# A change to a kernel

A Trainium2 kernel in raw Bass. Each change is traced through the code before it is run; then its result is given, and at the end why.

## The inputs

From the reference program:

~~~python
kernel_name = 'mk_flamingo_gated_d4_seqx_r8_2ff7d9'
~~~

The reference program's inputs, by name, type and shape:

~~~text
x: float32 [4, 512, 128]
ctx_1024: float32 [4, 154, 128]
mask_BxSxS2_bf0: bool [4, 512, 154]
g_xattn: float32 [4]
g_ffn: float32 [4]
L0_xattn_ln1_g: float32 [128]
L0_xattn_ln1_b: float32 [128]
L0_xattn_ln2_g: float32 [128]
L0_xattn_ln2_b: float32 [128]
L0_xattn_Wq: float32 [128, 1024]
L0_xattn_Wkv: float32 [128, 2048]
L0_xattn_Wo: float32 [1024, 128]
L0_ffn_gate_w: float32 [8, 128]
L0_ffn_gate_b: float32 [8]
L0_ffn_expert_bias: float32 [8]
L0_ffn_w1: float32 [8, 128, 512]
L0_ffn_b1: float32 [8, 512]
L0_ffn_w2: float32 [8, 512, 128]
L0_ffn_b2: float32 [8, 128]
L1_xattn_Wq: float32 [128, 128]
L1_xattn_bq: float32 [128]
L1_xattn_Wk: float32 [128, 128]
L1_xattn_bk: float32 [128]
L1_xattn_Wv: float32 [128, 128]
L1_xattn_bv: float32 [128]
L1_ffn_in_proj_w: float32 [384, 128]
L1_ffn_in_proj_b: float32 [384]
L1_ffn_out_w: float32 [128, 128]
L1_ffn_out_b: float32 [128]
L1_ffn_ln1_g: float32 [128]
L1_ffn_ln1_b: float32 [128]
L1_ffn_router_w: float32 [8, 128]
L1_ffn_router_b: float32 [8]
L1_ffn_w1: float32 [8, 128, 128]
L1_ffn_b1: float32 [8, 128]
L1_ffn_w2: float32 [8, 128, 128]
L1_ffn_b2: float32 [8, 128]
L1_ffn_ln2_g: float32 [128]
L1_ffn_ln2_b: float32 [128]
L2_xattn_Wq: float32 [128, 128]
L2_xattn_bq: float32 [128]
L2_xattn_Wk: float32 [128, 128]
L2_xattn_bk: float32 [128]
L2_xattn_Wv: float32 [128, 128]
L2_xattn_bv: float32 [128]
L2_xattn_Wo: float32 [128, 128]
L2_xattn_bo: float32 [128]
L2_ffn_w1_w: float32 [512, 128]
L2_ffn_w1_s: float32 [512]
L2_ffn_w2_w: float32 [512, 128]
L2_ffn_w2_s: float32 [512]
L2_ffn_h1_w: float32 [512, 512]
L2_ffn_h1_s: float32 [512]
L2_ffn_h2_w: float32 [512, 512]
L2_ffn_h2_s: float32 [512]
L2_ffn_w3_w: float32 [128, 512]
L2_ffn_w3_s: float32 [128]
L3_xattn_qkv_w: float32 [384, 128]
L3_xattn_qkv_b: float32 [384]
L3_xattn_sa_out_w: float32 [128, 128]
L3_xattn_sa_out_b: float32 [128]
L3_xattn_in_proj_w: float32 [384, 128]
L3_xattn_in_proj_b: float32 [384]
L3_xattn_mha_out_w: float32 [128, 128]
L3_xattn_mha_out_b: float32 [128]
L3_xattn_lin1_w: float32 [512, 128]
L3_xattn_lin1_b: float32 [512]
L3_xattn_lin2_w: float32 [128, 512]
L3_xattn_lin2_b: float32 [128]
L3_xattn_ln1_g: float32 [128]
L3_xattn_ln1_b: float32 [128]
L3_xattn_ln2_g: float32 [128]
L3_xattn_ln2_b: float32 [128]
L3_xattn_ln3_g: float32 [128]
L3_xattn_ln3_b: float32 [128]
L3_ffn_sim_matrix: float32 [128, 16]
L3_ffn_gates: float32 [16]
L3_ffn_q_proj: float32 [16, 128, 64]
L3_ffn_k_proj: float32 [16, 128, 64]
L3_ffn_v_proj: float32 [16, 128, 64]
L3_ffn_o_proj: float32 [16, 64, 128]
~~~

## The kernel

This version passes the check below. Parts that the changes do not touch are left out, as marked.

~~~python
from contextlib import ExitStack
import numpy as np
import concourse.bass as bass
from concourse import mybir
ALU = mybir.AluOpType
ACT = mybir.ActivationFunctionType
F32 = mybir.dt.float32
BF16 = mybir.dt.bfloat16
U8 = mybir.dt.uint8
U16 = mybir.dt.uint16
AX_X = mybir.AxisListType.X
P = 128
BATCH, SEQ, CTX = 4, 512, 154
TOKENS = BATCH * SEQ
TILES = TOKENS // P
QT = SEQ // P
CTX_ROWS = BATCH * CTX
CTX_TILES = -(-CTX_ROWS // P)
CTX_LAST = CTX_ROWS - (CTX_TILES - 1) * P
CTX_REST = CTX - P
BANK = 512
# ... lines 22 to 25 left out
PAIRS = H0 // 2
KEYS0 = SEQ + CTX
KT0 = -(-KEYS0 // P)
EXPERTS, FF = 8, 512
# ... lines 30 to 38 left out
HALF, TERMS = SEQ // 2, 12
# ... lines 40 to 101 left out
    at, out = 0, {}
# ... lines 103 to 106 left out
def constants():
# ... lines 108 to 112 left out
        own = row % WIDE // d == head % per_group
# ... lines 114 to 126 left out
    b["four_eyes"][0:CTX_REST] = np.tile(np.eye(CTX_REST, dtype=np.float32), (1, 4))
    one = np.zeros((P, E3, P), np.float32)
    two = np.zeros((P, E3 // 2, P), np.float32)
    for part in range(3):
# ... lines 131 to 137 left out
SUBS = BATCH * PAIRS * 2 * QT
UNITS = SUBS // 4
GROUPS0 = BATCH * PAIRS
# ... lines 141 to 155 left out
class Kernel:
# ... lines 157 to 178 left out
    def mark(self, name, *key, n=1):
        of = self.family(name)
        self.count[of] = self.count.get(of, 0) + n
        self.times[name] = self.times.get(name, 0) + n
        key = key or (self.times[name],)
        assert self.counting != ((name, *key) in self.value_of), (name, key)
        self.value_of[(name, *key)] = self.count[of]
        return self.s[of]
    def at(self, name, *key):
        return self.s[self.family(name)], 1 if self.counting else self.value_of[(name, *key)]
# ... lines 189 to 191 left out
    def bank(self, pe, k, *event, n=1):
        old = {}
        for i in range(k, k + n):
            if i in self.freed:
                old[self.freed[i]] = True
            self.freed[i] = event
        for name, *key in old:
            pe.wait_ge(*self.at(name, *key))
        return self.psum[:, k * BANK:(k + n) * BANK]
    def bank_of(self, k, width=BANK):
        return self.psum[:, k * BANK:k * BANK + width]
    def sb(self, name, shape, dt=F32):
        return self.ctx.enter_context(self.nc.sbuf_tensor(name, shape, dt))
    def place(self, *shape, dt=F32):
        n = int(np.prod(shape))
        words = n if dt == F32 else -(-n // 2)
        ap = self.work[:, self.work_at:self.work_at + words]
        self.work_at += words
        assert self.work_at <= self.work_words, self.work_at
        if dt != F32:
            ap = ap.bitcast(dt)
        if len(shape) == 2:
            return ap.rearrange("p (a b) -> p a b", a=shape[0])
        if len(shape) == 3:
            return ap.rearrange("p (a b c) -> p a b c", a=shape[0], b=shape[1])
        if len(shape) == 4:
            return ap.rearrange("p (a b c d) -> p a b c d", a=shape[0], b=shape[1], c=shape[2])
        return ap
    def rows_of(self, t, n=QT):
        return slice(QT * t, QT * t + n)
    def cols_of(self, b):
        return slice(b * SEQ, (b + 1) * SEQ)
    def memory(self, const_widths, const_b_widths):
# ... lines 225 to 228 left out
        self.xt = self.sb("xt", [P, TOKENS])
        self.context = self.sb("context", [P, BATCH, 2 * CTX])
        self.room = self.sb("norm_room", [P, 3 * BATCH, ROOM * QT])
        self.pair = self.sb("split", [P, 2, BANK], BF16)
        self.scratch = self.sb("scratch", [P, 4, P])
        self.gates = self.sb("gates", [P, 8])
        self.minus_half = self.sb("minus_half", [P, TILES])
        self.half = self.sb("half", [P, TILES])
# ... lines 237 to 242 stand in the diff
        self.const_b = self.sb("const_b", [P, sum(const_b_widths.values())], BF16)
        rows_at, self.rows_n = _offsets(ROWS)
        self.rows = self.sb("rows", [P, self.rows_n])
# ... lines 246 to 259 left out
        self.ctxn, self.whole = self.place(CTX_TILES, P), self.place(CTX_ROWS)
# ... lines 261 to 263 left out
        self.ctxn_t = self.sb("ctxn_t", [P, CTX_ROWS])
# ... lines 265 to 271 left out
    def load_weights(self, sp, k):
        out, src = self.weight_plan[k]
        sp.dma_start(out, src).then_inc(self.mark(f"dma_weights{k}", n=16), 16)
    def loads(self, sp):
        d, mark = self.dram, self.mark
# ... lines 277 to 283 left out
        sp.dma_start(self.ctx_rows[0:CTX_LAST, full, :], d["ctx"][full * P:CTX_ROWS, :]).then_inc(mark("dma_ctx", n=16), 16)
        self.load_weights(sp, 0)
# ... lines 286 to 293 stand in the diff
    def moments(self, ve, key, src, room, n=QT, r=P):
        stats, mv, var, _ = self.norm_room(room, n)
        for t in range(n):
            i = ve.bn_stats(stats[0:r, t, :], src[0:r, t, :])
# ... lines 298 to 302 left out
    def power(self, po, key, room, n=QT, r=P):
        _, _, var, rstd = self.norm_room(room, n)
        po.wait_ge(*self.at("variance", *key))
        po.tensor_tensor(rstd[0:r, :], var[0:r, :], self.minus_half[0:r, 0:n], ALU.pow).then_inc(self.mark("deviation", *key))
    def scale(self, ve, key, src, dst, room, n=QT, r=P, gain=None, bias=None):
        _, mv, _, rstd = self.norm_room(room, n)
# ... lines 309 to 327 left out
    def turn(self, pe, key, src, bank, norm=None, rows=P):
        if norm is not None:
            pe.wait_ge(*self.at("normed", *norm))
        ps = self.bank(pe, bank, "columns", *key)
        for j in range(src.shape[1]):
            i = pe.transpose(ps[:, j * P:j * P + rows], src[0:rows, j, :], self.eye[0:rows, 0:rows])
        i.then_inc(self.mark("turned", *key))
    def turned(self, ac, key, dst, bank, width=SEQ, scale=None, shift=None):
        ac.wait_ge(*self.at("turned", *key))
        if scale is None:
            ac.activation(dst, self.bank_of(bank, width), ACT.Copy).then_inc(self.mark("columns", *key))
        else:
            ac.activation(dst, self.bank_of(bank, width), ACT.Identity, bias=shift, scale=scale).then_inc(self.mark("columns", *key))
    def follow_turn(self, pe, stage, b, bank=7):
        self.turn(pe, ("follow", stage, b), self.xn[:, self.rows_of(b), :], bank, ("follow", stage, b))
    def follow_turned(self, ac, stage, b, bank=7):
        self.turned(ac, ("follow", stage, b), self.xt[:, self.cols_of(b)], bank)
    def columns(self, eng, stage, b):
        eng.wait_ge(*self.at("columns", "follow", stage, b))
    def products(self, pe, out, left, right, start, stop):
        for n, (a, b) in enumerate(((0, 0), (0, 1), (1, 0))):
            m = pe.matmul(out, left(a), right(b), start=start and n == 0, stop=stop and n == 2)
        return m
    def add_to_x(self, ve, t, psum, gate, row, factor=None, op=ALU.add):
# ... lines 352 to 358 left out
    def one_hot_of_max(self, ve, values, down, top, key, hot, best):
        wide = list(values.shape)
        places = down.unsqueeze(1).to_broadcast(wide)
        ve.wait_ge(*self.own("ve", ve.tensor_reduce(top, values, AX_X, ALU.max)))
        ve.wait_ge(*self.own("ve", ve.tensor_tensor(hot, values, top.unsqueeze(2).to_broadcast(wide), ALU.is_equal)))
        ve.wait_ge(*self.own("ve", ve.tensor_tensor(key, hot, places, ALU.mult)))
        ve.wait_ge(*self.own("ve", ve.tensor_reduce(best, key, AX_X, ALU.max)))
        return ve.tensor_tensor(hot, places, best.unsqueeze(2).to_broadcast(wide), ALU.is_equal)
    def token_products(self, pe, key, bank, weights, n):
        ps = self.bank(pe, bank, "logits", *key)
# ... lines 369 to 371 left out
    def turn_small(self, pe, key, src, n, banks):
        for b in range(BATCH):
            ps = self.bank(pe, banks[b], "small_columns", *key, b)
# ... lines 375 to 377 left out
    def turned_small(self, ac, key, out, n, banks):
        for b in range(BATCH):
            ac.wait_ge(*self.at("small_turned", *key, b))
            ac.activation(out[0:n, self.cols_of(b)], self.bank_of(banks[b])[0:n, :], ACT.Copy).then_inc(self.mark("small_columns", *key, b))
    def image_memory(self):
# ... lines 383 to 389 stand in the diff
        self.inverse = [self.place(4) for _ in range(2)]
# ... lines 391 to 396 stand in the diff
    def image_chores(self, i):
        out = []
        if 5 <= i < 20:
            out.append((("once", "once_scale", "again", "again_scale", "columns")[(i - 5) % 5], (i - 5) // 5 + 1))
        late = i - 8 * PAIRS - 7 - 6
        if late >= 0 and late % (8 * PAIRS) in (1, 2, 4) and late // (8 * PAIRS) < BATCH - 1:
            out.append(({1: "measure", 2: "scale", 4: "follow"}[late % (8 * PAIRS)], late // (8 * PAIRS)))
        return out
    def image_late(self, i):
        late = i - 8 * PAIRS - 7
        if late >= 0 and late % (8 * PAIRS) in (0, 2, 4, 6):
            return late // (8 * PAIRS), late % (8 * PAIRS) // 2
        return None
    def image_steps(self):
# ... lines 411 to 416 stand in the diff
        w = self.w[0]
        pe.wait_ge(*self.at("dma_const", 16))
# ... lines 419 to 421 left out
        self.turn(pe, ("ctxn", 0), self.ctxn[:, 0:QT, :], 1)
# ... lines 423 to 426 left out
        for part in range(4):
            self.image_project_pe(pe, 0, part)
# ... lines 429 to 438 stand in the diff
                                         self.spread[back % 2][:, j, :, :].rearrange("p h d -> p (h d)"), self.eye)
                    t.then_inc(self.mark("spread_turned"))
            if 2 <= i < SUBS + 2:
# ... lines 442 to 447 left out
            if self.image_late(i):
                b, t = self.image_late(i)
                pe.wait_ge(*self.at("mixed", 2 * PAIRS * (b + 1)))
                self.bank(pe, 7, "x0", QT * b + t + 1)
                for p in range(PAIRS):
                    m = pe.matmul(self.side[:, 0:P], self.mixed[:, p, t * P:(t + 1) * P], w["wo"][:, p * P:(p + 1) * P],
                                  start=p == 0, stop=p == PAIRS - 1)
                m.then_inc(self.mark("brought"))
# ... lines 456 to 485 stand in the diff
        qt = 2 * (u % 2) + j
# ... lines 487 to 496 left out
    def image_turn_pe(self, pe, i):
# ... lines 498 to 504 stand in the diff
                m = pe.transpose(ps[0:rows, c:c + P], prob[:, t * P:t * P + rows], self.eye)
            m.then_inc(self.mark("turned_a" if bank == 4 else "turned_b"))
# ... lines 507 to 521 stand in the diff
        x, xn = self.x, self.xn
        ve.memset(self.bank_b, 0.0).then_inc(self.mark("clean"))
        ve.wait_ge(*self.at("dma_x0", 16))
        self.moments(ve, ("in", 0, 0), x[:, 0:QT, :], self.in_room(0, 0))
        self.scale(ve, ("in", 0, 0), x[:, 0:QT, :], xn[:, 0:QT, :], self.in_room(0, 0))
        ve.wait_ge(*self.at("normed", "in", 0, 0))
        self.moments(ve, ("in", 0, 1), xn[:, 0:QT, :], self.in_room(0, 1))
        self.scale(ve, ("in", 0, 1), xn[:, 0:QT, :], xn[:, 0:QT, :], self.in_room(0, 1))
        ve.wait_ge(*self.at("dma_ctx", 32))
        a, z = slice(0, QT), slice(QT, QT + 1)
        self.moments(ve, ("ctx", 0), self.ctx_rows[:, a, :], self.ctx_room[0])
# ... lines 533 to 554 stand in the diff
            if 2 <= i < SUBS + 2:
                u, _, _, _, h, j = self.image_sub(i - 2)
                if u >= 2:
# ... lines 558 to 564 stand in the diff
                    ve.wait_ge(*self.at(f"dma_x{b}", 16))
                    self.moments(ve, ("in", b, 0), x[:, rows, :], self.in_room(b, 0))
                elif what == "once_scale":
                    self.scale(ve, ("in", b, 0), x[:, rows, :], xn[:, rows, :], self.in_room(b, 0))
                elif what == "again":
# ... lines 570 to 577 left out
            if self.image_late(i):
                b, t = self.image_late(i)
                if (b, t) == (0, 0):
                    ve.wait_ge(*self.at("gates", 1))
                ve.wait_ge(*self.at("brought", QT * b + t + 1))
# ... lines 583 to 589 stand in the diff
                q = self.q[n % 2]
                ve.wait_ge(*self.at("q_high", 2 * n + 1 + h))
                ve.scalar_tensor_tensor(q[other, h, :], side[own, 0:SEQ], D0 ** -0.5, q[own, h, :], ALU.mult,
                                        ALU.subtract).then_inc(self.mark("q_low"))
            else:
                k, c0, width = self.k[n % 2], (0, SEQ)[part - 1], (SEQ, CTX)[part - 1]
                if part == 1:
                    ve.wait_ge(*self.at("k_high", 4 * n + 1 + h))
                elif h == 0:
# ... lines 599 to 610 stand in the diff
            self.image_keep_ac(ac, 0, part)
        for i in self.image_steps():
            if i < SUBS:
                u, _, _, _, h, j = self.image_sub(i)
                if i >= 4:
                    ac.wait_ge(*self.at("turned_b", i - 3))
                if i % 4 == 0 and u >= 2:
                    ac.wait_ge(*self.at("inverted", u - 1))
# ... lines 619 to 626 stand in the diff
                    ac.wait_ge(*self.at("brought", QT * (b - 1) + 2 * (back % 2) + 2))
                ac.wait_ge(*self.at("spread_turned", back + 1))
                ac.activation(out, self.out_bank[:, 2 * P:4 * P], ACT.Copy).then_inc(self.mark("spread_kept"))
            if 2 <= i < SUBS + 2:
                u, _, _, _, h, j = self.image_sub(i - 2)
                if u >= 2:
# ... lines 633 to 649 stand in the diff
        if part == 0:
            if n >= 2:
                ac.wait_ge(*self.at("scores", 8 * n - 8))
            for h in (0, 1):
                own = slice(64 * h, 64 * h + 64)
                ac.activation(self.q[n % 2][own, h, :], side[own, 0:SEQ], ACT.Copy, scale=D0 ** -0.5).then_inc(self.mark("q_high"))
        elif part in (1, 2):
            c0, width = (0, SEQ)[part - 1], (SEQ, CTX)[part - 1]
            for h in (0, 1):
                own = slice(64 * h, 64 * h + 64)
                ac.activation(self.k[n % 2][own, h, 0, c0:c0 + width], side[own, 0:width], ACT.Copy).then_inc(self.mark("k_high"))
            if part == 2:
# ... lines 662 to 671 stand in the diff
        for k in (0, 1):
# ... lines 673 to 678 stand in the diff
            po.tensor_copy(self.context[:, :, c * CTX:(c + 1) * CTX], by_batch).then_inc(self.mark("context"))
# ... lines 680 to 687 stand in the diff
                by_head = self.inverse[back % 2].rearrange("p (j h) -> p j h", j=2).unsqueeze(3).to_broadcast([P, 2, 2, D0])
                po.tensor_copy(self.spread[back % 2], by_head).then_inc(self.mark("spread"))
            for what, b in self.image_chores(i):
                if what in ("once", "again"):
# ... lines 692 to 701 stand in the diff
                src = self.w[stage][name][:, c * BANK:(c + 1) * BANK]
                po.wait_ge(*self.own("po", po.tensor_copy(self.pair[:, 0, :], src)))
                i = po.tensor_tensor(self.pair[:, 1, :], src, self.pair[:, 0, :], ALU.subtract)
# ... lines 705 to 709 left out
    def image_sp(self, sp):
        self.loads(sp)
        for n in range(GROUPS0):
            for h in (0, 1):
                own, other = slice(64 * h, 64 * h + 64), slice(64 - 64 * h, 128 - 64 * h)
                k = self.k[n % 2]
                sp.wait_ge(*self.at("k_low", 4 * n + 3 + h))
# ... lines 717 to 726 left out
    def experts_pe(self, pe):
        w, xt = self.w[1], self.xt1
# ... lines 729 to 732 left out
        def up(k):
# ... lines 734 to 736 left out
            for f in range(FT):
                at = x * FF + f * P
                bank = self.bank(pe, (FT * k + f) % 5, "whole1", k, f)
                self.products(pe, bank, lambda part: w1[:, at // BANK, part, at % BANK:at % BANK + P],
                              lambda part: xt[:, part, self.cols_of(b)], True, True).then_inc(self.mark("up1", k, f))
# ... lines 742 to 781 left out
    def experts_ac(self, ac):
# ... lines 783 to 785 left out
        for k in range(BATCH * EXPERTS):
# ... lines 787 to 789 left out
            for f in range(FT):
# ... lines 791 to 796 left out
                ac.activation(self.whole1[n % 3], bank, ACT.Relu, bias=col).then_inc(self.mark("whole1", k, f))
# ... lines 798 to 804 left out
    def experts_ve(self, ve):
# ... lines 806 to 809 left out
        def lows(k):
            h = self.hidden1[k % 2]
            for f in range(FT):
                ve.wait_ge(*self.at("whole1", k, f))
                ve.tensor_tensor(h[:, 1, f, :], self.whole1[(FT * k + f) % 3], h[:, 0, f, :],
                                 ALU.subtract).then_inc(self.mark("hidden1", k, f))
# ... lines 816 to 830 left out
        src = self.bank_of(7, TILES * EXPERTS).rearrange("p (t n) -> p t n", t=TILES)
# ... lines 832 to 860 left out
    def experts_po(self, po):
        self.follow_power(po, 0, BATCH - 1)
        for b in range(BATCH - 1):
# ... lines 864 to 870 stand in the diff
        self.probs2 = [self.place(QT, CTX) for _ in range(2)]
        self.probs2_t = [self.place(2, SEQ) for _ in range(2)]
        self.neg2, self.total2, self.inv2 = ([self.place(QT) for _ in range(BATCH)] for _ in range(3))
    def onehead_pe(self, pe):
        w = self.w[2]
        parts = ((0, P), (1, CTX_REST))
# ... lines 877 to 897 left out
        for half in (0, 1):
# ... lines 899 to 901 left out
            m.then_inc(self.mark("keys2", half))
        for b in range(BATCH):
# ... lines 904 to 907 left out
            pe.matmul(bank, w["wq"], self.xt[:, self.cols_of(b)], start=True, stop=True).then_inc(self.mark("queries2", b))
# ... lines 909 to 929 left out
    def onehead_ac(self, ac):
# ... lines 931 to 933 left out
        for half in (0, 1):
            ac.wait_ge(*self.at("keys2", half))
            ac.activation(self.k2[:, 2 * half * CTX:2 * (half + 1) * CTX], self.bank_of(4 + half, 2 * CTX), ACT.Identity,
                          bias=w["bk"]).then_inc(self.mark("keyed2", half))
        for b in range(BATCH):
            if b == BATCH - 1:
                self.follow_turned(ac, 1, b)
            if b % 2:
                ac.wait_ge(*self.at("queries2", b))
                ac.activation(self.q2[:, self.cols_of(b)], self.bank_of(b), ACT.Identity, bias=w["bq"]).then_inc(self.mark("queried2_b", b))
        for b in range(BATCH + 1):
            if b < BATCH:
# ... lines 946 to 948 left out
                for t in range(QT):
                    if t % 2 == 0:
                        ac.wait_ge(*self.at("most2", b, t // 2))
                    src = self.bank_of(2 * (b % 2) + t // 2)[:, t % 2 * CTX:(t % 2 + 1) * CTX]
# ... lines 953 to 961 left out
    def onehead_ve(self, ve):
# ... lines 963 to 975 left out
        for b in range(BATCH + 1):
            if b < BATCH:
                for g in (0, 1):
                    ve.wait_ge(*self.at("scores2", b, g))
                    src = self.bank_of(2 * (b % 2) + g, 2 * CTX).rearrange("p (t k) -> p t k", t=2)
# ... lines 981 to 1057 left out
        for up, down, (what, b) in self.batch_loop():
# ... lines 1059 to 1078 left out
        ac.activation(self.score3, self.score3, ACT.Exp, scale=8 ** -0.5).then_inc(self.mark("exp3", 0))
# ... lines 1080 to 1088 left out
        for up, down, (what, b) in self.batch_loop():
# ... lines 1090 to 1120 left out
    def batch_ve(self, ve):
# ... lines 1122 to 1129 left out
        part = lambda n: qkv[:, :, n * P:(n + 1) * P]
# ... lines 1131 to 1142 left out
        ve.wait_ge(*self.own("ve", ve.tensor_reduce(most, by_key, AX_X, ALU.max)))
        ve.tensor_tensor(score, score, over(most), ALU.subtract).then_inc(self.mark("relative3"))
        ve.wait_ge(*self.at("exp3", 0))
        ve.wait_ge(*self.own("ve", ve.tensor_reduce(total, by_key, AX_X, ALU.add)))
        ve.wait_ge(*self.own("ve", ve.reciprocal(total, total)))
        ve.wait_ge(*self.own("ve", ve.tensor_tensor(score, score, over(total), ALU.mult)))
# ... lines 1149 to 1171 left out
        src = self.bank_of(6, TILES * EXPERTS).rearrange("p (t n) -> p t n", t=TILES)
        ve.tensor_tensor(probs, src, row["L1_ffn_router_b"].unsqueeze(1).to_broadcast(wide), ALU.add).then_inc(self.mark("logits", 3))
        ve.wait_ge(*self.at("logits", 3))
        ve.wait_ge(*self.own("ve", ve.tensor_reduce(self.top3, probs, AX_X, ALU.max)))
        ve.tensor_tensor(probs, probs, per_token(self.top3), ALU.subtract).then_inc(self.mark("centred3"))
        ve.wait_ge(*self.at("exp3", 1))
        ve.wait_ge(*self.own("ve", ve.tensor_reduce(self.mass3, probs, AX_X, ALU.add)))
        ve.wait_ge(*self.own("ve", ve.reciprocal(self.mass3, self.mass3)))
        ve.wait_ge(*self.own("ve", ve.tensor_tensor(probs, probs, per_token(self.mass3), ALU.mult)))
        i = self.one_hot_of_max(ve, probs, self.c["down8"], self.top3, self.key3a, hot, key1)
        ve.wait_ge(*self.own("ve", i))
        ve.wait_ge(*self.own("ve", ve.scalar_tensor_tensor(probs, hot, -4.0, probs, ALU.mult, ALU.add)))
        i = self.one_hot_of_max(ve, probs, self.c["down8"], self.top3, self.key3b, self.hot3b, key2)
        ve.wait_ge(*self.own("ve", i))
        ve.wait_ge(*self.own("ve", ve.tensor_tensor(key1, key1, key2, ALU.min)))
# ... lines 1187 to 1193 left out
        for up, down, (what, b) in self.batch_loop():
# ... lines 1195 to 1204 left out
        for what in ("measure", "scale"):
            self.batch_close_ve(ve, what, BATCH - 1)
    def batch_heads_ve(self, ve, b):
        rows = self.xn[:, self.rows_of(b), :]
        self.scale(ve, ("heads", b), rows, rows, self.room[:, 2 * BATCH + b, :], gain=self.row["L1_ffn_ln1_g"], bias=self.row["L1_ffn_ln1_b"])
    def batch_close_ve(self, ve, what, b):
        rows = self.xn[:, self.rows_of(b), :]
# ... lines 1212 to 1229 left out
        for up, down, (what, b) in self.batch_loop():
# ... lines 1231 to 1241 left out
        a.keys = [self.place(heads, CTX, dt=BF16) for _ in range(3)]
        a.keys_rest = [self.place(heads, CTX_REST, dt=BF16) for _ in range(3)]
        a.values = [self.place(a.chunks, GROUPS, WIDE) for _ in range(2)]
        a.terms = [self.place(HALF) for _ in range(TERMS)]
        a.exact = [self.place(SEQ) for _ in range(2)]
# ... lines 1247 to 1254 left out
        a.bv_wide, a.bias, a.bq_scaled = self.place(P), self.place(P), self.place(1)
# ... lines 1256 to 1297 left out
        rows = P if c < a.per_group else a.rest
# ... lines 1299 to 1305 left out
        for r, part in enumerate(order):
# ... lines 1307 to 1312 left out
    def context_pe(self, pe, a, brought):
# ... lines 1314 to 1336 left out
        bank = self.bank(pe, 7, "out_bias", s)
        pe.wait_ge(*self.at("bv_wide", s))
        pe.matmul(bank[:, 0:P], a.bv_wide, a.wo, start=True, stop=True).then_inc(self.mark("bv_out", s))
        for what, u, c, g in self.context_items(a):
            b, cols = u // 2, slice(u % 2 * HALF, (u % 2 + 1) * HALF)
# ... lines 1342 to 1408 left out
    def context_ac(self, ac, a):
        s = a.stage
        def query(b):
# ... lines 1412 to 1416 left out
            ac.activation(a.halves[b % 2][:, 0, :], self.bank_of(7), ACT.Identity, bias=a.bq_scaled,
                          scale=a.d ** -0.5).then_inc(self.mark("query_high", s, b))
# ... lines 1419 to 1421 left out
        for n in (0, 1):
            ac.wait_ge(*self.at("key", s, n))
            cols = slice(2 * n * CTX, 2 * (n + 1) * CTX)
# ... lines 1425 to 1428 left out
        for g in range(GROUPS):
            ac.wait_ge(*self.at("key_spread", s, g, 0))
            ac.activation(a.k4[:, g, 0:2 * CTX], self.bank_of((2 * g + 5) % 8, 2 * CTX), ACT.Identity,
                          bias=self.c["ones_at"]).then_inc(self.mark("key_rows_a", s, g))
            rows(0, g, 3 + g)
        for what, u, c, g in self.context_items(a):
            b, cols = u // 2, slice(u % 2 * HALF, (u % 2 + 1) * HALF)
# ... lines 1436 to 1452 left out
    def context_ve(self, ve, a, finish):
        s = a.stage
        for n in (0, 1):
            cols = slice(2 * n * CTX, 2 * (n + 1) * CTX)
# ... lines 1457 to 1465 left out
        for what, u, c, g in self.context_items(a):
# ... lines 1467 to 1485 left out
                ve.wait_ge(*self.own("ve", ve.tensor_copy(out[:, :, 0, :], most)))
# ... lines 1487 to 1553 left out
        _, raw = self.mask(b)
# ... lines 1555 to 1560 left out
    def mask_t_sp(self, sp, a, b):
        raw, src, name = a.mask_raw[b % 2], self.dram["mask_t"], f"dma_mask_t{b % 2}"
# ... lines 1563 to 1616 left out
    def scaled_pe(self, pe):
# ... lines 1618 to 1631 left out
        bank = self.bank(pe, 7, "square5", 1)
# ... lines 1633 to 1636 left out
        for step, layer, b in self.scaled_layers():
            if layer < 2:
                src = self.gated5[:, b] if layer == 0 else self.hidden5[0][b % 2]
# ... lines 1640 to 1687 left out
        src, out = self.xt[:, self.cols_of(b)], self.xt5[:, :, self.cols_of(b)]
        self.columns(ve, 4, b)
        ve.wait_ge(*self.own("ve", ve.tensor_copy(out[:, 0, :], src)))
# ... lines 1691 to 1716 left out
        ve.wait_ge(*self.own("ve", ve.tensor_scalar(self.square5, self.square5, 1e-12, None, ALU.max)))
# ... lines 1718 to 1720 left out
        ve.wait_ge(*self.own("ve", ve.tensor_scalar(self.gate, self.gate, 1.0, None, ALU.add)))
# ... lines 1722 to 1730 left out
                    ve.wait_ge(*self.own("ve", ve.tensor_copy(h[:, 0, o, :], self.whole5[n % 2])))
# ... lines 1732 to 1805 left out
        for what in ("values", "first"):
# ... lines 1807 to 1819 left out
    def decoder_norm_ve(self, ve, which, b, gain=None):
        rows, room = self.xn[:, self.rows_of(b), :], self.room[:, 2 * BATCH + b, :]
# ... lines 1822 to 1842 left out
        ve.wait_ge(*self.own("ve", ve.tensor_tensor(delta, delta, score, ALU.mult)))
# ... lines 1844 to 1850 left out
            ve.wait_ge(*self.own("ve", ve.tensor_tensor(rows, rows, row["L3_xattn_sa_out_b"].unsqueeze(1).to_broadcast([P, QT, P]), ALU.add)))
# ... lines 1852 to 1874 left out
            ve.wait_ge(*self.own("ve", ve.tensor_tensor(rows, rows, row["L3_xattn_lin2_b"].unsqueeze(1).to_broadcast([P, QT, P]), ALU.add)))
# ... lines 1876 to 1948 left out
        def products(b, x):
            n = E3 * b + x
            z = self.scaled7[n % 4]
            if x == 0:
                self.bank(pe, 4, "projected7_k", b)
            pe.wait_ge(*self.at("scaled7", n))
            pe.matmul(self.bank_of(4), w["qk"][:, x * P:(x + 1) * P], z, start=x == 0, stop=x == E3 - 1)
            if x == 0:
                self.bank(pe, 5, "projected7_v", b)
            o = slice(64 * (x % 2), 64 * (x % 2) + 64)
            pe.matmul(self.bank_of(5)[o, :], w["v"][:, x * D3:(x + 1) * D3], z, start=x < 2, stop=x >= E3 - 2).then_inc(self.mark("products7", n))
# ... lines 1960 to 2057 left out
        ve.wait_ge(*self.own("ve", ve.tensor_scalar(length, length, 1e-12, None, ALU.max)))
# ... lines 2059 to 2062 left out
        ve.wait_ge(*self.own("ve", ve.tensor_tensor(logits, logits, per_token(length), ALU.mult)))
        ve.wait_ge(*self.own("ve", ve.tensor_tensor(logits, logits, self.gate.unsqueeze(1).to_broadcast(wide), ALU.subtract)))
        ve.wait_ge(*self.own("ve", ve.tensor_scalar(active, logits, 0.0, None, ALU.is_gt)))
        ve.wait_ge(*self.own("ve", ve.tensor_reduce(idle, active, AX_X, ALU.add)))
# ... lines 2067 to 2069 left out
        ve.wait_ge(*self.own("ve", ve.scalar_tensor_tensor(rest, self.hot7a, CAUSAL, logits, ALU.mult, ALU.add)))
        i = self.one_hot_of_max(ve, rest, self.c["down16"], self.top7, self.key7, self.hot7b, self.best7)
        ve.wait_ge(*self.own("ve", i))
        ve.wait_ge(*self.own("ve", ve.tensor_tensor(self.hot7a, self.hot7a, self.hot7b, ALU.add)))
        ve.wait_ge(*self.own("ve", ve.tensor_tensor(self.hot7a, self.hot7a, per_token(idle), ALU.mult)))
        ve.wait_ge(*self.own("ve", ve.tensor_tensor(active, active, self.hot7a, ALU.add)))
        ve.wait_ge(*self.own("ve", ve.tensor_scalar(active, active, 1.0, -CAUSAL, ALU.subtract, ALU.mult)))
        ve.wait_ge(*self.own("ve", ve.scalar_tensor_tensor(logits, logits, 0.0, active, ALU.max, ALU.add)))
        ve.wait_ge(*self.own("ve", ve.tensor_reduce(self.top7, logits, AX_X, ALU.max)))
        ve.tensor_tensor(logits, logits, per_token(self.top7), ALU.subtract).then_inc(self.mark("centred7"))
        ve.wait_ge(*self.at("exp7_mix", 1))
        ve.wait_ge(*self.own("ve", ve.tensor_reduce(self.total7, logits, AX_X, ALU.add)))
        ve.wait_ge(*self.own("ve", ve.reciprocal(self.total7, self.total7)))
        ve.tensor_tensor(logits, logits, per_token(self.total7), ALU.mult).then_inc(self.mark("mix7"))
        mix, parts, left = self.mix7_t, self.parts7, self.rest7_t
# ... lines 2085 to 2205 left out
def kernel(**inputs):
# ... lines 2207 to 2222 left out
    for name, a in arrays.items():
        a = np.ascontiguousarray(a)
        feed[f"in_{name}"] = a
        dram[name] = nc.dram_tensor(f"in_{name}", a.shape, mybir.dt.from_np(a.dtype), kind="ExternalInput").ap()
    dram["out"] = nc.dram_tensor("out", (TOKENS, P), F32, kind="ExternalOutput").ap()
# ... lines 2228 to 2230 left out
~~~

## The check

Each version is built for the chip and then run in the instruction-level simulator with its race detector on. The run must end, and the outputs must be finite and agree with the reference within bounds. A version can fail by a data race, a semaphore race, a deadlock, NaN or inf, wrong values, a read of memory that it has not written, or a refusal by the build. The simulator fills memory that was never written with NaN and refuses most reads of bytes that still belong to an earlier tile.

## Change 1, to the kernel above

~~~diff
--- before.py
+++ after.py
@@ -237,6 +237,7 @@
         self.sim, self.gate = self.sb("similarity", [P, E3])[:, :], self.sb("router_gate", [P, E3])[:, :]
         self.slots = {"a": self.sb("weights_a", [P, 4116]), "b": self.sb("weights_b", [P, 8232]),
                       "c": self.sb("weights_c", [P, 3484])}
+        self.later = self.slots["c"]
         self.work_words = 21800
         self.work = self.sb("work", [P, self.work_words])
         self.const = self.sb("const", [P, sum(const_widths.values())])
@@ -286,8 +287,7 @@
         sp.dma_start(self.rows[:, :], d["rows"].to_broadcast([P, self.rows_n])).then_inc(mark("dma_rows", n=16), 16)
         sp.dma_start(self.const_b[:, :].bitcast(U16), d["const_b"]).then_inc(mark("dma_const_b", n=16), 16)
         sp.dma_start(self.small[:, :], d["small"]).then_inc(mark("dma_small", n=16), 16)
-        for k in (1, 2, 3, 4):
-            self.load_weights(sp, k)
+        self.load_weights(sp, 1)
     def norm_room(self, room, n):
         stats, mv = (room[:, a * n:z * n].rearrange("p (t k) -> p t k", t=n) for a, z in ((0, 6), (6, 8)))
         return stats, mv, room[:, 8 * n:9 * n], room[:, 9 * n:10 * n]
@@ -383,7 +383,7 @@
         self.work_at = self.stage0_at
         self.q = [self.place(2, SEQ, dt=BF16) for _ in range(2)]
         self.k = [self.place(2, 2, KEYS0, dt=BF16) for _ in range(2)]
-        self.v = [self.place(KT0, P) for _ in range(3)]
+        self.v = [self.place(KT0, 2, P, dt=BF16) for _ in range(3)]
         self.probs = [self.place(KEYS0) for _ in range(4)]
         self.probs_t = [self.place(2, KT0, 2 * P) for _ in range(2)]
         self.sums = [self.place(4) for _ in range(2)]
@@ -391,6 +391,11 @@
         self.spread = [self.place(2, 2, D0) for _ in range(2)]
         self.neg_max = [self.place(1) for _ in range(4)]
         self.mixed = self.place(PAIRS, SEQ)
+        self.probs_parts = [t.rearrange("p h t n -> p (h t n)").bitcast(BF16).rearrange("p (h t n s) -> p h t n s", h=2, t=KT0, s=2)
+                            for t in self.probs_t]
+        self.weights_low = self.later[:, 0:1536].bitcast(BF16)
+        self.x_parts = [self.later[:, a:a + SEQ].bitcast(BF16).rearrange("p (s n) -> p s n", s=2) for a in (1536, 1536 + SEQ)]
+        self.ctxn_parts = self.later[:, 1536 + 2 * SEQ:1536 + 2 * SEQ + CTX_ROWS].bitcast(BF16).rearrange("p (s n) -> p s n", s=2)
         self.slot = [self.psum[:, 0:2 * BANK], self.psum[:, 2 * BANK:4 * BANK]]
         self.bank_a, self.bank_b = self.psum[:, 4 * BANK:5 * BANK], self.psum[:, 5 * BANK:6 * BANK]
         self.out_bank, self.side = self.psum[:, 6 * BANK:7 * BANK], self.psum[:, 7 * BANK:8 * BANK]
@@ -411,6 +416,15 @@
         return range(SUBS + 15)
     def image_sub(self, i):
         return i // 4, i // 8, i // 8 // PAIRS, i // 8 % PAIRS, i % 4 // 2, i % 2
+    def image_back(self, i):
+        back, part = i // 4 - 2, i % 4
+        return (back, part) if 0 <= back < UNITS and part < 3 else (None, 0)
+    def image_parts(self, n):
+        w, p = self.w[0], n % PAIRS
+        high = lambda name, at: w[name][:, at:at + P].bitcast(BF16).rearrange("p (n s) -> p n s", s=2)[:, :, 1]
+        low = lambda at: self.weights_low[:, at:at + P]
+        return ((high("wq", p * P), low(p * P)), (high("wkv", p * P), low(1024 + p * P)),
+                (high("wkv", 1024 + p * P), low(2048 + p * P)), self.x_parts[n // PAIRS % 2])
     def in_room(self, b, k):
         return self.once_room[:, 2 * b + k, :]
     def image_pe(self, pe):
@@ -429,10 +443,10 @@
         for i in self.image_steps():
             if i < SUBS:
                 self.image_scores_pe(pe, i)
-            back, part = (i - 3) // 4 - 1, (i - 3) % 4
-            if 0 <= back < UNITS:
-                self.image_weigh_pe(pe, back, ((0, 1), (2, 3), (4,), (5,))[part])
-                if part == 3:
+            back, part = self.image_back(i)
+            if back is not None:
+                self.image_weigh_pe(pe, back, ((0, 1), (2, 3), (4, 5))[part])
+                if part == 2:
                     pe.wait_ge(*self.at("spread", back + 1))
                     for j in (0, 1):
                         t = pe.transpose(self.out_bank[:, (2 + j) * P:(3 + j) * P],
@@ -456,30 +470,30 @@
             if i // 8 + 1 < GROUPS0 and i % 8 in (0, 2, 4, 6):
                 self.image_project_pe(pe, i // 8 + 1, i % 8 // 2)
     def image_project_pe(self, pe, n, part):
-        w, side = self.w[0], self.side
-        b, p = n // PAIRS, n % PAIRS
-        own = slice(p * P, (p + 1) * P)
-        values = w["wkv"][:, 1024 + p * P:1024 + (p + 1) * P]
+        side, b = self.side, n // PAIRS
+        queries, keys, values, x = self.image_parts(n)
         if part == 0:
-            pe.wait_ge(*self.at("columns", "in", b))
+            pe.wait_ge(*self.at("x_low0", b))
+            pe.wait_ge(*self.at("weight_low", n % PAIRS // 4, 0))
             self.bank(pe, 7, "q_low", 2 * n + 2)
-            m = pe.matmul(side[:, 0:SEQ], w["wq"][:, own], self.xt[:, self.cols_of(b)], start=True, stop=True)
+            m = self.products(pe, side, lambda s: queries[s], lambda s: x[:, s, :], True, True)
         elif part == 1:
+            pe.wait_ge(*self.at("weight_low", n % PAIRS // 4, 1))
             self.bank(pe, 7, "k_low", 4 * n + 2)
-            m = pe.matmul(side[:, 0:SEQ], w["wkv"][:, own], self.xt[:, self.cols_of(b)], start=True, stop=True)
+            m = self.products(pe, side, lambda s: keys[s], lambda s: x[:, s, :], True, True)
         elif part == 2:
-            self.bank(pe, 7, "k_low", 4 * n + 4)
+            self.bank(pe, 7, "v_low", 3 * n + 2)
             if n == 0:
-                pe.wait_ge(*self.at("columns", "ctxn", 1))
-            c0 = b * CTX
-            pe.matmul(side[:, 0:CTX], w["wkv"][:, own], self.ctxn_t[:, c0:c0 + CTX], start=True, stop=True)
-            pe.matmul(side[:, 2 * P:3 * P], self.ctxn_t[:, c0:c0 + P], values, start=True, stop=True)
-            m = pe.matmul(side[0:CTX_REST, 3 * P:4 * P], self.ctxn_t[:, c0 + P:c0 + CTX], values, start=True, stop=True)
+                pe.wait_ge(*self.at("ctxn_low", 1))
+            pe.wait_ge(*self.at("weight_low", n % PAIRS // 4, 2))
+            c, c0 = self.ctxn_parts, b * CTX
+            self.products(pe, side[:, 0:CTX], lambda s: keys[s], lambda s: c[:, s, c0:c0 + CTX], True, True)
+            self.products(pe, side[:, 2 * P:3 * P], lambda s: c[:, s, c0:c0 + P], lambda s: values[s], True, True)
+            m = self.products(pe, side[0:CTX_REST, 3 * P:4 * P], lambda s: c[:, s, c0 + P:c0 + CTX], lambda s: values[s], True, True)
         else:
-            self.bank(pe, 7, "v_kept", 3 * n + 3)
+            self.bank(pe, 7, "v_low", 3 * n + 3)
             for t in range(QT):
-                m = pe.matmul(side[:, t * P:(t + 1) * P], self.xt[:, b * SEQ + t * P:b * SEQ + (t + 1) * P], values,
-                              start=True, stop=True)
+                m = self.products(pe, side[:, t * P:(t + 1) * P], lambda s: x[:, s, t * P:(t + 1) * P], lambda s: values[s], True, True)
         m.then_inc(self.mark("projected"))
     def image_scores_pe(self, pe, i):
         u, n, b, p, h, j = self.image_sub(i)
@@ -498,7 +512,7 @@
         prob = self.probs[i % 4]
         pe.wait_ge(*self.at("exp", i + 1))
         for bank, tiles, name in ((4, range(0, 4), "kept_a"), (5, range(4, KT0), "kept_b")):
-            ps = self.bank(pe, bank, name, i + 1)
+            ps = self.bank(pe, bank, *((name, i) if bank == 4 or (i % 4) else ("low_c", i // 4)))
             for t in tiles:
                 rows = min(P, KEYS0 - t * P)
                 c = (t - tiles[0]) * P
@@ -507,15 +521,19 @@
     def image_weigh_pe(self, pe, u, tiles):
         n = u // 2
         if tiles[0] == 0:
-            pe.wait_ge(*self.at("kept_a", 4 * u + 4))
-            pe.wait_ge(*self.at("kept_b", 4 * u + 4))
-            pe.wait_ge(*self.at("v_kept", 3 * n + 3))
+            pe.wait_ge(*self.at("low_a", 4 * u + 3))
+            pe.wait_ge(*self.at("v_low", 3 * n + 3))
             self.bank(pe, 6, "mixed", u + 1)
+        elif tiles[0] == 4:
+            pe.wait_ge(*self.at("low_b", 4 * u + 3))
+            pe.wait_ge(*self.at("low_c", u))
         for t in tiles:
             rows = min(P, KEYS0 - t * P)
-            for h in (0, 1):
-                m = pe.matmul(self.out_bank[64 * h:64 * h + 64, 0:2 * P], self.v[n % 3][0:rows, t, 64 * h:64 * h + 64],
-                              self.probs_t[u % 2][0:rows, h, t, :], start=t == 0, stop=t == KT0 - 1)
+            for which, (of_values, of_probs) in enumerate(((0, 1), (1, 1), (0, 0))):
+                for h in (0, 1):
+                    m = pe.matmul(self.out_bank[64 * h:64 * h + 64, 0:2 * P], self.v[n % 3][0:rows, t, of_values, 64 * h:64 * h + 64],
+                                  self.probs_parts[u % 2][0:rows, h, t, :, of_probs], start=t == 0 and which == 0,
+                                  stop=t == KT0 - 1 and which == 2)
         if tiles[-1] == KT0 - 1:
             m.then_inc(self.mark("weighed"))
     def image_ve(self, ve):
@@ -533,22 +551,22 @@
         self.scale(ve, ("ctx", 0), self.ctx_rows[:, a, :], self.ctxn[:, a, :], self.ctx_room[0])
         self.moments(ve, ("ctx", 1), self.ctx_rows[:, z, :], self.ctx_room[1][:, 0:ROOM], 1, CTX_LAST)
         self.scale(ve, ("ctx", 1), self.ctx_rows[:, z, :], self.ctxn[:, z, :], self.ctx_room[1][:, 0:ROOM], 1, CTX_LAST)
-        for part in (0, 1, 2):
+        for part in range(4):
             self.image_lows_ve(ve, 0, part)
         for i in self.image_steps():
             if i < SUBS:
                 u = i // 4
                 ve.wait_ge(*self.at("scores", i + 1))
                 ve.tensor_reduce(self.neg_max[i % 4], self.slot[i % 2][:, 0:KEYS0], AX_X, ALU.max, negate=True).then_inc(self.mark("max"))
-            if i >= 1 and (i - 1) // 8 + 1 < GROUPS0 and (i - 1) % 8 in (0, 2, 4):
+            if i >= 1 and (i - 1) // 8 + 1 < GROUPS0 and (i - 1) % 8 in (0, 2, 4, 6):
                 self.image_lows_ve(ve, (i - 1) // 8 + 1, (i - 1) % 8 // 2)
-            back, part = (i - 3) // 4 - 1, (i - 3) % 4
-            if 0 <= back < UNITS and part == 0:
+            back, part = self.image_back(i)
+            if back is not None and part == 0:
                 ve.wait_ge(*self.at("exp", 4 * back + 4))
                 if back >= 2:
                     ve.wait_ge(*self.at("spread", back - 1))
                 ve.reciprocal(self.inverse[back % 2], self.sums[back % 2]).then_inc(self.mark("inverted"))
-            if 0 <= back < UNITS and part == 3:
+            if back is not None and part == 2:
                 out = self.mixed[:, back // 2 % PAIRS, back % 2 * 2 * P:(back % 2 + 1) * 2 * P]
                 ve.wait_ge(*self.at("spread_kept", back + 1))
                 ve.tensor_tensor(out, self.out_bank[:, 0:2 * P], out, ALU.mult).then_inc(self.mark("mixed"))
@@ -558,7 +576,12 @@
                     ve.wait_ge(*self.at("weighed", u - 1))
                 ve.wait_ge(*self.at("turned_b", i - 1))
                 ve.tensor_copy(self.probs_t[u % 2][:, h, 4:KT0, j * P:(j + 1) * P],
-                               self.bank_b[:, 0:2 * P].rearrange("p (t n) -> p t n", t=2)).then_inc(self.mark("kept_b"))
+                               self.bank_b[:, 0:2 * P].rearrange("p (t n) -> p t n", t=2)).then_inc(self.mark("kept_b", i - 2))
+                if (h, j) == (0, 0):
+                    ve.wait_ge(*self.at("kept_b", i - 2))
+                    parts = self.probs_parts[u % 2][:, h, 4:KT0, 0:P, :]
+                    ve.tensor_tensor(parts[:, :, :, 0], self.bank_b[:, 0:2 * P].rearrange("p (t n) -> p t n", t=2), parts[:, :, :, 1],
+                                     ALU.subtract).then_inc(self.mark("low_c", u))
             for what, b in self.image_chores(i):
                 rows = self.rows_of(b)
                 if what == "once":
@@ -583,7 +606,12 @@
                 tile = self.x[:, QT * b + t, :]
                 ve.scalar_tensor_tensor(tile, self.side[:, 0:P], self.gates[:, 0:1], tile, ALU.mult, ALU.add).then_inc(self.mark("x0"))
     def image_lows_ve(self, ve, n, part):
-        side = self.side
+        side, v = self.side, self.v[n % 3]
+        if part == 3:
+            ve.wait_ge(*self.at("v_kept", 3 * n + 3))
+            ve.tensor_tensor(v[:, 0:QT, 1, :], side.rearrange("p (t n) -> p t n", t=QT), v[:, 0:QT, 0, :],
+                             ALU.subtract).then_inc(self.mark("v_low"))
+            return
         for h in (0, 1):
             own, other = slice(64 * h, 64 * h + 64), slice(64 - 64 * h, 128 - 64 * h)
             if part == 0:
@@ -599,12 +627,19 @@
                     ve.wait_ge(*self.at("v_kept", 3 * n + 2))
                 ve.tensor_tensor(k[own, h, 1, c0:c0 + width], side[own, 0:width], k[own, h, 0, c0:c0 + width],
                                  ALU.subtract).then_inc(self.mark("k_low"))
+        if part == 2:
+            ve.tensor_tensor(v[:, 4, 1, :], side[:, 2 * P:3 * P], v[:, 4, 0, :], ALU.subtract).then_inc(self.mark("v_low"))
+            ve.tensor_tensor(v[0:CTX_REST, 5, 1, :], side[0:CTX_REST, 3 * P:4 * P], v[0:CTX_REST, 5, 0, :],
+                             ALU.subtract).then_inc(self.mark("v_low"))
     def image_ac(self, ac):
         w = self.w[0]
         ac.wait_ge(*self.at("dma_weights0", 16))
-        self.turned(ac, ("in", 0), self.xt[:, 0:SEQ], 0, SEQ, w["ln2_g"], w["ln2_b"])
+        self.image_columns_ac(ac, 0, 0)
         self.turned(ac, ("ctxn", 0), self.ctxn_t[:, 0:SEQ], 1, SEQ, w["ln1_g"], w["ln1_b"])
         self.turned(ac, ("ctxn", 1), self.ctxn_t[:, SEQ:CTX_ROWS], 2, CTX_LAST, w["ln1_g"], w["ln1_b"])
+        for a, z in ((0, SEQ), (SEQ, CTX_ROWS)):
+            ac.wait_ge(*self.at("columns", "ctxn", int(a > 0)))
+            ac.activation(self.ctxn_parts[:, 0, a:z], self.ctxn_t[:, a:z], ACT.Copy).then_inc(self.mark("ctxn_high", int(a > 0)))
         self.turned(ac, ("ctx", 0), self.whole[:, 0:SEQ], 3)
         self.turned(ac, ("ctx", 1), self.whole[:, SEQ:CTX_ROWS], 6, CTX_LAST)
         for part in range(4):
@@ -619,8 +654,8 @@
                 ac.wait_ge(*self.at("max", i + 1))
                 ac.activation(self.probs[i % 4], self.slot[i % 2][:, 0:KEYS0], ACT.Exp, bias=self.neg_max[i % 4],
                               accum_out=self.sums[u % 2][:, 2 * j + h:2 * j + h + 1]).then_inc(self.mark("exp"))
-            back, part = (i - 3) // 4 - 1, (i - 3) % 4
-            if 0 <= back < UNITS and part == 3:
+            back, part = self.image_back(i)
+            if back is not None and part == 2:
                 out = self.mixed[:, back // 2 % PAIRS, back % 2 * 2 * P:(back % 2 + 1) * 2 * P]
                 b = back // 2 // PAIRS
                 if b >= 1:
@@ -633,17 +668,24 @@
                     ac.wait_ge(*self.at("weighed", u - 1))
                 ac.wait_ge(*self.at("turned_a", i - 1))
                 ac.activation(self.probs_t[u % 2][:, h, 0:4, j * P:(j + 1) * P],
-                              self.bank_a.rearrange("p (t n) -> p t n", t=4), ACT.Copy).then_inc(self.mark("kept_a"))
+                              self.bank_a.rearrange("p (t n) -> p t n", t=4), ACT.Copy).then_inc(self.mark("kept_a", i - 2))
             if i == 4:
                 ac.wait_ge(*self.at("dma_rows", 16))
                 ac.activation(self.gates[:, :], self.rows[:, 0:8], ACT.Tanh).then_inc(self.mark("gates"))
             for what, b in self.image_chores(i):
                 if what == "columns":
-                    self.turned(ac, ("in", b), self.xt[:, self.cols_of(b)], 5, SEQ, w["ln2_g"], w["ln2_b"])
+                    self.image_columns_ac(ac, b, 5)
                 elif what == "follow":
                     self.follow_turned(ac, 0, b, 5)
             if i // 8 + 1 < GROUPS0 and i % 8 in (0, 2, 4, 6):
                 self.image_keep_ac(ac, i // 8 + 1, i % 8 // 2)
+    def image_columns_ac(self, ac, b, bank):
+        w = self.w[0]
+        if b >= 2:
+            ac.wait_ge(*self.at("projected", 4 * PAIRS * (b - 1)))
+        ac.wait_ge(*self.at("turned", "in", b))
+        ac.activation(self.x_parts[b % 2][:, 0, :], self.bank_of(bank), ACT.Identity, bias=w["ln2_b"], scale=w["ln2_g"])
+        self.turned(ac, ("in", b), self.xt[:, self.cols_of(b)], bank, SEQ, w["ln2_g"], w["ln2_b"])
     def image_keep_ac(self, ac, n, part):
         side = self.side
         ac.wait_ge(*self.at("projected", 4 * n + part + 1))
@@ -662,10 +704,10 @@
                 if n >= 3:
                     ac.wait_ge(*self.at("weighed", 2 * n - 4))
                 v = self.v[n % 3]
-                ac.activation(v[:, 4, :], side[:, 2 * P:3 * P], ACT.Copy).then_inc(self.mark("v_kept"))
-                ac.activation(v[0:CTX_REST, 5, :], side[0:CTX_REST, 3 * P:4 * P], ACT.Copy).then_inc(self.mark("v_kept"))
+                ac.activation(v[:, 4, 0, :], side[:, 2 * P:3 * P], ACT.Copy).then_inc(self.mark("v_kept"))
+                ac.activation(v[0:CTX_REST, 5, 0, :], side[0:CTX_REST, 3 * P:4 * P], ACT.Copy).then_inc(self.mark("v_kept"))
         else:
-            ac.activation(self.v[n % 3][:, 0:QT, :], side.rearrange("p (t n) -> p t n", t=QT), ACT.Copy).then_inc(self.mark("v_kept"))
+            ac.activation(self.v[n % 3][:, 0:QT, 0, :], side.rearrange("p (t n) -> p t n", t=QT), ACT.Copy).then_inc(self.mark("v_kept"))
     def image_po(self, po):
         po.memset(self.half[:, :], 0.5)
         po.wait_ge(*self.own("po", po.memset(self.minus_half[:, :], -0.5)))
@@ -673,6 +715,19 @@
             self.power(po, ("in", 0, k), self.in_room(0, k))
         self.power(po, ("ctx", 0), self.ctx_room[0])
         self.power(po, ("ctx", 1), self.ctx_room[1][:, 0:ROOM], 1, CTX_LAST)
+        self.image_x_low_po(po, 0)
+        po.wait_ge(*self.at("dma_weights0", 16))
+        for half in (0, 1):
+            for part, (name, at) in enumerate((("wq", 0), ("wkv", 0), ("wkv", 1024))):
+                at += half * BANK
+                src = self.w[0][name][:, at:at + BANK]
+                po.tensor_tensor(self.weights_low[:, part * 1024 + half * BANK:part * 1024 + (half + 1) * BANK], src,
+                                 src.bitcast(BF16).rearrange("p (n s) -> p n s", s=2)[:, :, 1], ALU.subtract).then_inc(self.mark("weight_low", half, part))
+            if half == 0:
+                for part, (a, z) in enumerate(((0, SEQ), (SEQ, CTX_ROWS))):
+                    po.wait_ge(*self.at("ctxn_high", part))
+                    po.tensor_tensor(self.ctxn_parts[:, 1, a:z], self.ctxn_t[:, a:z], self.ctxn_parts[:, 0, a:z],
+                                     ALU.subtract).then_inc(self.mark("ctxn_low", part))
         po.wait_ge(*self.at("columns", "ctx", 1))
         by_batch = self.whole.rearrange("p (b k) -> p b k", b=BATCH)
         for c in (0, 1):
@@ -680,8 +735,8 @@
         po.wait_ge(*self.at("dma_weights1", 16))
         pieces = self.split_po(po, 1, ("w1", "w2"))
         for i in self.image_steps():
-            back, part = (i - 3) // 4 - 1, (i - 3) % 4
-            if 0 <= back < UNITS and part == 0:
+            back, part = self.image_back(i)
+            if back is not None and part == 0:
                 if back >= 2:
                     po.wait_ge(*self.at("spread_turned", back - 1))
                 po.wait_ge(*self.at("inverted", back + 1))
@@ -692,10 +747,28 @@
                     self.power(po, ("in", b, int(what == "again")), self.in_room(b, int(what == "again")))
                 elif what == "measure":
                     self.follow_power(po, 0, b)
-            if i >= 64 and i % 4 == 3:
+                elif what == "columns":
+                    self.image_x_low_po(po, b)
+            if 3 <= i < SUBS + 3:
+                u, _, _, _, h, j = self.image_sub(i - 3)
+                cols = slice(j * P, (j + 1) * P)
+                po.wait_ge(*self.at("kept_a", i - 3))
+                for tiles, event in (((0, 4), "low_a"), ((4, KT0), "low_b")):
+                    if event == "low_b":
+                        if (h, j) == (0, 0):
+                            continue
+                        po.wait_ge(*self.at("kept_b", i - 3))
+                    exact = self.probs_t[u % 2][:, h, tiles[0]:tiles[1], cols]
+                    parts = self.probs_parts[u % 2][:, h, tiles[0]:tiles[1], cols, :]
+                    po.tensor_tensor(parts[:, :, :, 0], exact, parts[:, :, :, 1], ALU.subtract).then_inc(self.mark(event, i - 3))
+            if i >= 32 and i % 4 == 0:
                 next(pieces, None)
         for _ in pieces:
             pass
+    def image_x_low_po(self, po, b):
+        po.wait_ge(*self.at("columns", "in", b))
+        po.tensor_tensor(self.x_parts[b % 2][:, 1, :], self.xt[:, self.cols_of(b)], self.x_parts[b % 2][:, 0, :],
+                         ALU.subtract).then_inc(self.mark("x_low0", b))
     def split_po(self, po, stage, names):
         for name in names:
             for c in range(self.w[stage][name].shape[1] // BANK):
@@ -864,7 +937,8 @@
             self.follow_power(po, 1, b)
     def experts_sp(self, sp):
         self.barrier(sp, 1)
-        self.load_weights(sp, 7)
+        for k in (2, 3, 4, 7):
+            self.load_weights(sp, k)
     def onehead_memory(self):
         self.work_at = 0
         self.k2, self.q2, self.v2 = self.place(CTX_ROWS), self.place(TOKENS), self.place(2 * BATCH, P)
~~~

### Trace

1. The diff in order.
   - `later` names slot "c" (3484 words).
   - `loads` issues weights 1 only. Weights 2, 3, 4 move to `experts_sp`, after its barrier.
   - `v` becomes `[KT0, 2, P]` bf16. `probs_parts`, `weights_low`, `x_parts` and `ctxn_parts` are new views.
   - `image_back` and `image_parts` are new helpers.
   - PE: the weighing moves to three parts, projections become three bf16 products, and the waits become `x_low0`, `weight_low`, `ctxn_low`, `v_low`, `low_a`, `low_b`, `low_c`. Banks 4, 5, 6 and 7 are touched.
   - VE: `v_low`, `low_c`, and a fourth part of lows.
   - AC: `ctxn_high`, `image_columns_ac` with a new wait on `projected`, and high halves of `v`.
   - GpSimd: low parts of weights, context, x and probabilities, with split pieces moved to `i >= 32 and i % 4 == 0`.

2. Sizes. One `v` was 6·128 = 768 words. Now it is 6·2·128 bf16 values, also 768 words, so the work area does not grow. In slot "c", `weights_low` takes words 0 to 1535, the two `x_parts` take 1536 to 2559, and `ctxn_parts` takes 616 words up to 3175, inside 3484. `weights_low` holds 3·1024 bf16 values, which fits 1536 words.

3. Who else writes slot "c" in this stage? The loads of weights 2, 3 and 4 are now issued after `self.barrier(sp, 1)`. The plan that assigns loads to slots is left out, so nothing more is claimed about weights 1.

4. PAIRS. `weight_low` has halves 0 and 1, picked by `n % PAIRS // 4`, and each of the three parts is 1024 columns wide with P = 128 per pair. That gives PAIRS = 8. Hence GROUPS0 = 32, SUBS = 4·8·2·4 = 256 and UNITS = 64.

5. Do the probability splits close? For i = 0, AC writes tiles 0 to 3 and marks `kept_a` 0. GpSimd waits on it, reads the fp32 words and puts the low part into half-word s=0, leaving the upper half s=1 as the high part. Each element is read at the address where its low half is written. For tiles 4 and 5 at sub (0, 0), VE waits on its own `kept_b` and reads bank 5 against the high half. The next PE transpose into bank 5 uses `low_c` for `i % 4 == 0`, which closes that bank. PE waits for `low_a` and `low_b` at 4u+3 and `low_c` at u before weighing unit u. These keys exist: `low_b` skips only the (0, 0) sub. This closes.

6. Does `v_low` count rightly? Part 2 marks it twice and part 3 once, three per group. The part 2 bank event is 3n+2, the part 3 event is 3n+3, and PE weighs after 3n+3. VE reads the high half in part 3 after `v_kept` 3n+3. This agrees.

7. The first x columns. For b = 0, `image_columns_ac` has no new wait. It writes `x_parts[0]` high from bank 0, and `turned` then marks `columns`. GpSimd waits on `columns` and marks `x_low0`, which PE part 0 waits on. ScalarE is strict FIFO by the Trainium skill's PSUM page, and the mark is on the later instruction. Closed for b = 0.

8. The same helper for b = 2. It begins:
   `if b >= 2: ac.wait_ge(*self.at("projected", 4 * PAIRS * (b - 1)))`.
   `x_parts[b % 2]` has two buffers, so b = 2 reuses buffer 0 and must follow all projections of batch 0. With PAIRS = 8 the value is 32 for b = 2 and 64 for b = 3. Groups 0 to 7 mark `projected` four times each, so 32 is the last part of group 7. As a WAR guard the count is right. The question is when AC reaches the wait.

9. `image_chores` is printed and lies between diff hunks, unchanged:
   `if 5 <= i < 20: out.append((("once", ..., "columns")[(i - 5) % 5], (i - 5) // 5 + 1))`.
   "columns" falls where (i − 5) % 5 = 4: i = 9 gives b = 1, i = 14 gives 9 // 5 + 1 = 2, and i = 19 gives b = 3. So AC meets the wait for `projected` 32 at step 14.

10. When does PE produce the 32nd mark? Group 0 is projected before the loop. Inside, `if i // 8 + 1 < GROUPS0 and i % 8 in (0, 2, 4, 6): self.image_project_pe(pe, i // 8 + 1, i % 8 // 2)`. Group 7 part 3 comes at i // 8 = 6 and i % 8 = 6, which is step 54. By step 14 PE has issued group 0 (4 marks), group 1 (8 marks by step 6) and group 2 parts 0 to 3 (steps 8, 10, 12, 14), at most 12 marks.

11. Can PE run from step 14 to step 54 while AC stands at step 14? AC has issued `exp` for i = 0 to 14, `exp` 15 in count, and `kept_a` up to i − 2 = 12. `image_turn_pe` has `pe.wait_ge(*self.at("exp", i + 1))`, so the turn of sub 15 needs `exp` 16, which AC issues at step 15, behind the blocked wait. The projections need AC as well: bank 7 for the next group waits on `q_low`, `k_low` and `v_low`. VE makes these after `q_high`, `k_high` and `v_kept`, which come from `image_keep_ac`. That call stands after the chores in the AC body, so even the keep for group 2 part 3 at step 14 is behind the wait. Group 3 part 0 in bank 7 needs the `v_low` of group 2 part 3, which cannot be produced. PE stops at about 12 marks.

12. Could another increment reach 32? `self.mark("projected")` appears only at the end of `image_project_pe`. If `family` shares a semaphore with other names, the value is the running count at this same mark and is not lowered. The `family` lines are left out, but `value_of` of key 32 is set at the 32nd mark. AC is a single in-order queue, so nothing behind the wait overtakes it.

13. The cycle is therefore AC step 14 waiting on PE step 54, which waits on AC steps 14 and 15 and later. The removed code called `self.turned` directly with `xt`, which has separate columns per batch, so no such wait existed. The b = 3 wait on 64 at step 19 has the same form.

14. Remaining places, briefly. The GpSimd operands are all SBUF, so its ban from PSUM is respected. Accumulation in `image_weigh_pe` starts at t = 0, which == 0, per half of partitions, and ends at the last tile. No refusal follows from the printed lines.

15. Weighing: the wait at step 14 blocks on every schedule, because both sides are fixed by program order and by counts. No earlier race or bad read was found in the first fourteen steps. The forecast is that the run stops in a deadlock between the scalar queue and the tensor queue.

Verdict before the run: it deadlocks (chance of passing: 4 in 100).

### Result

The version deadlocked.

~~~text
DeadlockException: Deadlock detected!
simulate(): machine quiescent with 15 timeline(s) still parked — deadlock:
  Core 0: ACT waits for PE, PE waits for ACT.
  Core 0: ACT is stuck at I-21088 (EventSemaphore, just before kernel.py:687): projected (Sem107) is 12 and must be >= 32. PE I-525 (Matmult, kernel.py:349) would add 1, but comes 30 instructions after I-487, where PE is stuck; 147 more instructions would add to it.
  Core 0: PE is stuck at I-487 (Matmult, kernel.py:519): columns (Sem113) is 6 and must be >= 7. ACT I-21091 (Activation, kernel.py:340) would add 1, but c
~~~

## Trying a fix

Steps 8 to 13 found it. ACT at line 687 needs `projected` 32 and has 12; PE, at line 519, needs `columns` 7 and has 6. The guard is right, so `columns` must move past steps 54 and 118, before projections at 120 and 184 read `x_low0`.

~~~diff
--- before.py
+++ after.py
@@ -402,6 +402,8 @@
     def image_chores(self, i):
         out = []
-        if 5 <= i < 20:
+        if 5 <= i < 20 and (i < 10 or i % 5 != 4):
             out.append((("once", "once_scale", "again", "again_scale", "columns")[(i - 5) % 5], (i - 5) // 5 + 1))
+        if i in (8 * PAIRS - 7, 16 * PAIRS - 7):
+            out.append(("columns", (i + 7) // (8 * PAIRS) + 1))
         late = i - 8 * PAIRS - 7 - 6
         if late >= 0 and late % (8 * PAIRS) in (1, 2, 4) and late // (8 * PAIRS) < BATCH - 1:
~~~

Columns of batches 2 and 3 move to steps 57 and 121. The 32nd and 64th `projected` marks come at steps 54 and 118, and the first readers at 120 and 184, so both guards can pass before the new columns are needed. No space is added. The left-out PE lines likely follow `image_chores` and bank 5 is guarded by keyed events. The main risk is a fault that the deadlock hid, in the split parts or the delayed weight loads. Chance of passing: 77 in 100.

The patched version passed the check.

The run confirms that the wait for 32 and the later one for 64 can both be met; the patched version was not run on a chip. The patch cures the fault and keeps the guard and both buffers. It gives up only the early `columns` chores of batches 2 and 3, that is the turn, the copies and the low part of x; their normalising chores stay early. The forecast guessed at the left-out PE lines, and the pass agrees with that guess. No hunk of the change was tested alone.

## Why change 1 failed

The rule, from the code and the message: each queue runs in order, so when each of two queues waits on an increment that stands behind the other's wait, neither can move. Before the change, every batch's columns went only to its own part of `xt`, so the early chore overwrote no columns that a projection had yet to read; it waited for PE's transpose (`turned`), but not for PE's projections. A chip would hang too; the Trainium skill's page on debugging hangs lists unsatisfiable semaphore waits.

The trace in hindsight. Step 1 is loose: `loads` still issues weights 0 as well as weights 1. Step 5 is loose too: PE waits for `low_a` before unit u, but for `low_b` only before its tiles 4 and 5. Steps 9 to 11 decided it and hold. The `exp` and bank 7 dependencies of step 11 stand, but the message shows a nearer one, the seventh `columns`, marked by the same helper just behind its wait. Step 12 left open whether the left-out `family` lines alter the count; the printed counts settle that for this wait. The b = 3 wait in step 13 was not reached in the failing run; the patched version moves that chore to i = 121 and passes. Step 3 leaves the plan that assigns loads to slots open; the patched version's pass shows no conflict in slot "c", but does not test that step alone.

To carry over. When a change adds a wait, for the reuse of a buffer or for anything else, to a step of a software-pipelined loop, compute the iteration at which the waiting queue reaches it and the one at which the awaited count is produced, and check that the producer needs nothing queued behind the wait.
